# A change to a kernel

A Trainium2 kernel in raw Bass. Each change is traced through the code before it is run; then its result is given, and at the end why.

## The inputs

From the reference program:

~~~python
kernel_name = 'mk_prb_d1_jaxref_r8_18aa20'
~~~

The reference program's inputs, by name, type and shape:

~~~text
L0_attn_x: float32 [2, 1024, 256]
L0_attn_wq_down: float32 [256, 192]
L0_attn_wq_nope: float32 [192, 2048]
L0_attn_wq_rope: float32 [192, 1024]
L0_attn_wkv_down: float32 [256, 64]
L0_attn_wv_up: float32 [64, 3072]
L0_attn_wk_nope: float32 [64, 2048]
L0_attn_wk_rope: float32 [64, 1024]
L0_attn_wo: float32 [3072, 256]
L0_ffn_gate_w: float32 [32, 256]
L0_ffn_w_gate_proj: float32 [32, 96, 256]
L0_ffn_w_up_proj: float32 [32, 96, 256]
L0_ffn_w_down_proj: float32 [32, 256, 96]
~~~

## The kernel

This version passes the check below. Parts that the changes do not touch are left out, as marked.

~~~python
import numpy as np
import concourse.bass as bass
import concourse.mybir as mybir
from contextlib import ExitStack
F32 = mybir.dt.float32
F32R = mybir.dt.float32r
BF16 = mybir.dt.bfloat16
ALU = mybir.AluOpType
ACT = mybir.ActivationFunctionType
AXX = mybir.AxisListType.X
B, T, C = 2, 1024, 256
N = B * T
H, DN, DR = 16, 128, 64
D = DN + DR
QR, KVR = 192, 64
E, I, TOPK = 32, 96, 8
P = 128
NT = N // P
CH = 512
NCH = N // CH
TPC = CH // P
PAIRS = H // 2
# ... lines 23 to 25 left out
IT = E * I // P
PAIRSWAP = [x ^ 1 for x in range(32)]
def ge(engine, semaphore, value):
    if not isinstance(value, int) or value > 0:
        engine.wait_ge(semaphore, value)
def tensors(nc, ctx, specs):
    return [ctx.enter_context(nc.sbuf_tensor(name, shape, dt)) for name, shape, dt in specs]
# ... lines 33 to 36 left out
        for at, e in ((0, 1), (64, 0)):
# ... lines 38 to 40 left out
def prepare(nc, d, keep):
    ctx = ExitStack()
    with ctx:
        ident = keep["ident"]
# ... lines 45 to 49 left out
        xT, = tensors(nc, ctx, [("xT", [P, 2, N], F32)])
        ps_t = [[ctx.enter_context(nc.psum_tensor(f"ps_t{h}{k}", [P, CH], F32)) for k in range(2)] for h in range(2)]
        ps_l = [ctx.enter_context(nc.psum_tensor(f"ps_l{k}", [P, CH], F32)) for k in range(3)]
        ps_n = ctx.enter_context(nc.psum_tensor("ps_n", [P, CH], F32))
        sem = lambda name: ctx.enter_context(nc.semaphore(name))
        x_loaded = [sem(f"x_loaded{g}") for g in range(NCH)]
# ... lines 56 to 177 left out
        def _(pe):
# ... lines 179 to 188 left out
            for g in range(NCH):
# ... lines 190 to 193 left out
                for m, lows in ((2, 3), (0, 4), (1, 5)):
                    ge(pe, lo_done, 5 * (g - 1) + lows if g else 0)
                    ge(pe, hi_copied, 7 * (g - 1) + lows if g else 0)
                    for k in range(2):
                        mm = nc.tensor.matmul(ps_l[m][:, :], wl[:, k, m * P:(m + 1) * P], xT[:, k, s], start=k == 0, stop=k == 1)
                    mm.then_inc(latent_ready, 1)
                ge(pe, hi_copied, 7 * g)
                for j in range(TPC):
                    for k in range(2):
                        mm = nc.tensor.matmul(ps_n[:, j * (KVR + E):(j + 1) * (KVR + E)], xT[:, k, (g * TPC + j) * P:(g * TPC + j + 1) * P],
                                              wkg[:, k, :], start=k == 0, stop=k == 1)
                mm.then_inc(natural_ready, 1)
                if g == 1:
                    turn(3)
# ... lines 208 to 232 stand in the diff
        n = AFTER_FIRST + len(LATER) * (i - 1) + pos
        return n, n % 2
    return i * len(LATER) + (AFTER_FIRST - len(LATER) + pos), (AFTER_FIRST + pos) % 2
def misc_predecessor(i, b, name):
    if b is None:
        at = PROLOGUE.index(name) - 2
        return (0, None, PROLOGUE[at]) if at >= 0 else None
# ... lines 240 to 246 stand in the diff
    c, j = (0, k) if k < TPC else (1, k - TPC)
    return c, j, max(0, j * P - c * CH), j * P >= c * CH
RING = 3
def ring_of(k):
# ... lines 251 to 254 left out
    last = max(q for q in range(len(steps)) if q % RING == r % RING)
# ... lines 256 to 262 left out
PIECES = pieces()
NP = len(PIECES)
PIECE_AT = dict(zip([(5, 2), (5, 3)] + [(k, n) for k in (6, 7, 8, 9) for n in range(4)] + [(k, n) for k in (10, 11) for n in range(3)],
                    range(NP)))
assert len(PIECE_AT) == NP
SIDE = {(0, 0): ["QR0"], (0, 1): ["KR0"], (1, 0): ["QR1"], (1, 1): ["KR1"], (2, 0): ["Lp"], (2, 1): ["QL0"], (3, 0): ["QL1"],
# ... lines 269 to 274 stand in the diff
        khi, klo, kvn = keep["khi"], keep["klo"], keep["kvn"]
        qhi, qlo = ([[ctx.enter_context(nc.sbuf_tensor(f"q{w}{b}{e}", [P, T], F32R)) for e in range(2)] for b in range(B)]
                    for w in ("hi", "lo"))
        cosv, sinv, ident, ones, raw_a, raw_b = (keep[n] for n in ("cosv", "sinv", "ident", "ones", "raw_a", "raw_b"))
        ident16, ones16, mask16, rhi, rlo, lhi, llo = (keep[n] for n in ("ident16", "ones16", "mask16", "rhi", "rlo", "lhi", "llo"))
        rest, shifted, top, total = tensors(nc, ctx, [
# ... lines 281 to 288 stand in the diff
        yacc = keep["yacc"]
        bank = lambda name: ctx.enter_context(nc.psum_tensor(name, [P, CH], F32))
        ps_s = [bank(f"ps_s{k}") for k in range(3)]
        ps_m = [bank(f"ps_m{k}") for k in range(2)]
        ps_o = bank("ps_o")
        ps_x = [bank(f"ps_x{k}") for k in range(2)]
        sem = lambda name: ctx.enter_context(nc.semaphore(name))
        a_loaded, b_loaded = sem("a_loaded"), sem("b_loaded")
        route_step, route_exp = sem("route_step"), sem("route_exp")
        scores_ready, exp_done, pv_done = sem("scores_ready"), sem("exp_done"), sem("pv_done")
        misc_ready = sem("misc_ready")
# ... lines 300 to 305 stand in the diff
        o_copied, rec_done, on_done, ohi_done, olo_done, y_added = (sem("o_copied"), sem("rec_done"), sem("on_done"),
                                                                    sem("ohi_done"), sem("olo_done"), sem("y_added"))
# ... lines 308 to 315 stand in the diff
                return first[:, c, e, off:]
            return ring[:, ring_of(k)[0], e, off:]
        def sums(s, c, j, e):
            return (sum_pool if e else sum_dve), s * 10 + (3 + j if c else j)
        def consumed(i, b, name):
# ... lines 321 to 330 left out
            if name in ("L0", "Lp"):
                return rec_done, s * 2 + (name == "L0")
# ... lines 333 to 345 stand in the diff
                _, x = misc(i, b, name)
                last = misc_predecessor(i, b, name)
                if last is not None:
                    pe.wait_ge(*consumed(*last))
# ... lines 350 to 413 left out
            def values(s, b, k):
                c, j, off, _ = step_of(k)
                last = k in (TPC - 1, STEPS - 1)
                if j == 0:
                    ge(pe, o_copied, s * 2 + c)
                for e in range(2):
# ... lines 420 to 425 stand in the diff
                def products(out):
                    for e in range(2):
                        mm = nc.tensor.matmul(out[64 * e:64 * e + 64, :], ones[:, 0:64], first[:, c, e, :], start=True, stop=True)
                    return mm
                side(i, b, name, products)
            def project_out(i, b, name, s, c, m):
                pe.wait_ge(b_split, i * 2 + 2 if name[1] != "p" or b else i * 2)
                pe.wait_ge(olo_done, s * 2 + c + 1)
                def products(out):
                    cols = slice(m * P, (m + 1) * P)
                    nc.tensor.matmul(out[:, :], bhi[:, cols], ohi[:, :], start=True, stop=False)
                    nc.tensor.matmul(out[:, :], bhi[:, cols], olo[:, :], start=False, stop=False)
                    return nc.tensor.matmul(out[:, :], blo[:, cols], ohi[:, :], start=False, stop=True)
                side(i, b, name, products)
# ... lines 440 to 450 stand in the diff
                                elif name == "Lp":
                                    if earlier:
# ... lines 453 to 458 left out
                                elif name[0] == "Y":
                                    project_out(i, b, name, s, 0, int(name[1]))
# ... lines 461 to 467 stand in the diff
                        side_work(0)
                        scores(s, b, k, 1)
# ... lines 470 to 472 left out
                        elif earlier:
                            values(s - 1, 1 - b, STEPS - 1)
# ... lines 475 to 480 stand in the diff
                piece(0, n, 0)
# ... lines 482 to 488 stand in the diff
            for e in range(2):
                mm = nc.tensor.matmul(ps_x[n % 2][64 * e:64 * e + 64, :], ones[:, 0:64], first[:, 1, e, :], start=True, stop=True)
            mm.then_inc(misc_ready, 1)
            pe.wait_ge(olo_done, 2 * s + 2)
            for m in range(2):
                out, cols = ps_x[(n + 1 + m) % 2], slice(m * P, (m + 1) * P)
# ... lines 495 to 498 left out
        def _(act):
# ... lines 500 to 513 left out
                nc.scalar.activation(probs(k, e), ps_s[(2 * k + e) % 3][:, off:], ACT.Exp, scale=SCALE).then_inc(exp_done, 1)
            def first_free(i, b, c):
# ... lines 516 to 524 stand in the diff
                act.wait_ge(misc_ready, n + 1)
                cs = slice(c * CH, (c + 1) * CH)
                nc.scalar.activation(qhi[to_b][1][0:64, cs], ps_x[x][0:64, :], ACT.Copy).then_inc(hi_done, 1)
                nc.scalar.activation(qhi[to_b][0][64:P, cs], ps_x[x][64:P, :], ACT.Copy).then_inc(hi_done, 1)
            def rope_hi(s, c, to_b):
                cs = slice(c * CH, (c + 1) * CH)
                for g, to in ((2 * c, qhi), (2 * c + 1, khi)):
                    act.wait_ge(rope_sum, s * 4 + g + 1)
                    nc.scalar.activation(to[to_b][0][0:64, cs], t1[0:64, g, :], ACT.Copy).then_inc(hi_done, 1)
                    nc.scalar.activation(to[to_b][1][64:P, cs], t1[64:P, g, :], ACT.Copy).then_inc(hi_done, 1)
# ... lines 535 to 546 left out
            def copy_out(s, c):
                act.wait_ge(pv_done, s * U + (U if c else 8))
                ge(act, on_done, s * 2 + c)
                nc.scalar.activation(oe[:, :], ps_o[:, :], ACT.Copy).then_inc(o_copied, 1)
            def out_hi(s, c, last_y):
                act.wait_ge(on_done, s * 2 + c + 1)
                if last_y is not None:
                    act.wait_ge(misc_ready, last_y + 1)
                nc.scalar.activation(ohi[:, :], on[:, :], ACT.Copy).then_inc(ohi_done, 1)
# ... lines 556 to 567 stand in the diff
                            copy_out(s - 1, 1)
# ... lines 569 to 587 stand in the diff
            for c in range(2):
                latent_hi(0, None, c, 0)
            for c in range(2):
                rope_hi(0, c, 0)
            shift_matrix(0, 0)
# ... lines 593 to 599 stand in the diff
                n, x = misc(i, b, name)
# ... lines 601 to 603 left out
                nc.vector.tensor_tensor(t1[:, g, :], ps_x[x][:, :], cosv[:, c * CH:(c + 1) * CH], ALU.mult).then_inc(rope_in, 1)
                nc.vector.stream_shuffle(sh[:, g, :], ps_x[x][:, :], PAIRSWAP).then_inc(rope_in, 1)
            def latent_low(i, b, c, s, to_b):
                _, x = misc(i, b, f"QL{c}")
                cs = slice(c * CH, (c + 1) * CH)
                dve.wait_ge(hi_done, s * 12 + 2 * c + 2)
                nc.vector.tensor_tensor(qlo[to_b][1][0:64, cs], ps_x[x][0:64, :], qhi[to_b][1][0:64, cs].bitcast(F32),
                                        ALU.subtract).then_inc(latent_lo, 1)
                nc.vector.tensor_tensor(qlo[to_b][0][64:P, cs], ps_x[x][64:P, :], qhi[to_b][0][64:P, cs].bitcast(F32),
                                        ALU.subtract).then_inc(latent_lo, 1)
# ... lines 614 to 642 left out
            def add_probs(s, k):
                c, j, off, _ = step_of(k)
                dve.wait_ge(exp_done, s * U + 2 * k + 1)
                if j == 1:
                    dve.wait_ge(pv_done, s * U + 2 * (k - 1) + 1)
                else:
                    dve.wait_ge(*sums(s, c, j - 1, 0))
                nc.vector.tensor_tensor(first[:, c, 0, off:], first[:, c, 0, off:], probs(k, 0), ALU.add).then_inc(sum_dve, 1)
# ... lines 651 to 658 left out
            def add_out(n, x, s, b, c, m):
                dve.wait_ge(misc_ready, n + 1)
                ge(dve, y_added, s * 4 + 2 * c + m - 4)
                at = slice(b * T + c * CH, b * T + (c + 1) * CH)
                nc.vector.tensor_tensor(yacc[:, m, at], yacc[:, m, at], ps_x[x][:, :], ALU.add).then_inc(y_added, 1)
            def rope(i, b, c, s):
                for g, name in ((2 * c, f"QR{c}"), (2 * c + 1, f"KR{c}")):
                    rope_products(i, b, name, g, s)
# ... lines 667 to 695 stand in the diff
                        if k % TPC or k > TPC:
                            add_probs(s, k)
# ... lines 698 to 707 left out
            def route_weights():
# ... lines 709 to 718 left out
                for half in range(2):
                    nc.vector.tensor_tensor(w2[:, :, half * E:(half + 1) * E], rest[:, :, :],
                                            total[:, :].rearrange("p (n o) -> p n o", o=1).broadcast_to([P, NT, E]),
                                            ALU.mult).then_inc(route_step, 1)
            for c in range(2):
                rope(0, None, c, 0)
            for c in range(2):
                latent_low(0, None, c, 0, 0)
            for n in range(NP):
# ... lines 728 to 734 stand in the diff
        @block.gpsimd
        def _(pool):
            def rope_sum_of(s, g):
                c = g // 2
                pool.wait_ge(rope_in, s * 8 + 2 * g + 2)
                nc.gpsimd.tensor_tensor(sh[:, g, :], sh[:, g, :], sinv[:, c * CH:(c + 1) * CH], ALU.mult).then_inc(rope_sin, 1)
                pool.wait_ge(rope_sin, s * 4 + g + 1)
                nc.gpsimd.tensor_tensor(t1[:, g, :], t1[:, g, :], sh[:, g, :], ALU.add).then_inc(rope_sum, 1)
# ... lines 743 to 754 left out
            def add_probs(s, k):
                c, j, off, _ = step_of(k)
                pool.wait_ge(exp_done, s * U + 2 * k + 2)
                if j == 1:
                    pool.wait_ge(pv_done, s * U + 2 * (k - 1) + 2)
                else:
                    pool.wait_ge(*sums(s, c, j - 1, 1))
                nc.gpsimd.tensor_tensor(first[:, c, 1, off:], first[:, c, 1, off:], probs(k, 1), ALU.add).then_inc(sum_pool, 1)
            def out_low(s, c):
                pool.wait_ge(ohi_done, s * 2 + c + 1)
                nc.gpsimd.tensor_tensor(olo[:, :], on[:, :], ohi[:, :].bitcast(F32), ALU.subtract).then_inc(olo_done, 1)
# ... lines 766 to 779 stand in the diff
                        add_probs(s, k)
                        if k == 7:
                            out_low(s, 0)
# ... lines 783 to 789 stand in the diff
            for g in range(4):
# ... lines 791 to 823 stand in the diff
        xv = d["x"].rearrange("(n p) c -> p n c", p=P)
        ov = out.rearrange("(n p) c -> p n c", p=P)
        def tiles_loop(engine, body):
            body(0)
            with engine.Fori(1, IT // SLOTS) as i:
# ... lines 829 to 843 stand in the diff
                        sp.dma_start(xres[:, :, :], xv).then_inc(res_loaded, 16)
                    if isinstance(i, int) and r:
                        sp.wait_ge(y_final, r * TR)
                        sp.dma_start(ov[:, (r - 1) * TR:r * TR, :], yout[:, (r - 1) * TR:r * TR, :]).then_inc(stored, 16)
                tiles_loop(sp, body)
            at = (ROUNDS - 1) * TR
            for half in range(2):
                tiles = slice(at + half * (TR // 2), at + (half + 1) * (TR // 2))
                sp.wait_ge(y_final, tiles.stop)
                sp.dma_start(ov[:, tiles, :], yout[:, tiles, :]).then_inc(stored, 16)
            sp.wait_ge(stored, 16 * (ROUNDS + 1))
            for q in range(SLOTS):
# ... lines 856 to 865 stand in the diff
                pe.wait_ge(h_lo, i * (SLOTS * UNITS) + (r * UR + q * UNITS + c + 1))
                if first:
# ... lines 868 to 876 stand in the diff
                    if t % 2 == 0:
                        pe.wait_ge(y_summed, r * 4 + 2 * (t // TPC) + 2)
                        ge(pe, y_final, r * TR + t)
                    for m in range(2):
                        mm = nc.tensor.transpose(ps_t[:, (t % 2) * C + m * P:(t % 2) * C + (m + 1) * P],
                                                 yacc[:, m, r * ROUND + t * P:r * ROUND + (t + 1) * P], ident[:, :])
                    mm.then_inc(y_transposed, 1)
            for r in range(ROUNDS):
                pe.wait_ge(x_lo, 2 * r + 2)
                def body(i):
                    for q in range(SLOTS):
                        for c in range(UNITS):
                            n = i * (SLOTS * UNITS) + (r * UR + q * UNITS + c)
                            tokens = slice((r * UNITS + c) * CH, (r * UNITS + c + 1) * CH)
# ... lines 891 to 905 stand in the diff
                            elif q:
                                down(r, i, q - 1, UNITS - 1, isinstance(i, int) and q == 1)
# ... lines 908 to 915 left out
        def _(act):
# ... lines 917 to 932 stand in the diff
                        for c in range(UNITS):
                            n = i * (SLOTS * UNITS) + (r * UR + q * UNITS + c)
                            act.wait_ge(gate_ready, n + 1)
                            ge(act, h_done, n - 1)
                            nc.scalar.activation(gs[:, c, :], ps_g[:, :], ACT.Silu).then_inc(silu_done, 1)
                            if c == 0:
                                split_weights(i + (r * (IT // SLOTS) + (q == SLOTS - 1)), (q + 1) % SLOTS, i * SLOTS + (r * IT + q + 1))
                            act.wait_ge(h_done, n + 1)
                            nc.scalar.activation(hh[:, c, :], hf[:, c, :], ACT.Copy).then_inc(h_hi, 1)
                    if isinstance(i, int) and r + 1 < ROUNDS:
                        split_x(r + 1)
                tiles_loop(act, body)
        @block.vector
        def _(dve):
            def split_x(r):
# ... lines 948 to 957 stand in the diff
                    dve.wait_ge(y_transposed, r * TR + t + 2)
# ... lines 959 to 971 stand in the diff
                        for c in range(UNITS):
                            n = i * (SLOTS * UNITS) + (r * UR + q * UNITS + c)
                            dve.wait_ge(silu_done, n + 1)
                            dve.wait_ge(weights_bcast, n + 1)
                            nc.vector.tensor_tensor(gs[:, c, :], gs[:, c, :], ps_w[:, :], ALU.mult).then_inc(gated, 1)
                            dve.wait_ge(gated, n + 1)
                            dve.wait_ge(up_ready, n + 1)
                            ge(dve, h_lo, n - 1)
                            nc.vector.tensor_tensor(hf[:, c, :], gs[:, c, :], ps_u[:, :], ALU.mult).then_inc(h_done, 1)
                            if c == 0:
                                split_weights((q + 1) % SLOTS, i * SLOTS + (r * IT + q + 1))
                    if isinstance(i, int) and r + 1 < ROUNDS:
                        split_x(r + 1)
                    if isinstance(i, int) and r:
                        add_residual(r - 1)
                tiles_loop(dve, body)
                for c in range(UNITS):
                    dve.wait_ge(down_done, (r + 1) * UR - (UNITS - 1 - c))
                    for m in range(2):
                        at = slice(r * ROUND + c * CH, r * ROUND + (c + 1) * CH)
# ... lines 992 to 994 left out
        def _(pool):
            for r in range(ROUNDS):
                def body(i):
                    for q in range(SLOTS):
                        for c in range(UNITS):
                            n = i * (SLOTS * UNITS) + (r * UR + q * UNITS + c)
                            pool.wait_ge(h_hi, n + 1)
                            ge(pool, down_done, n - 1)
                            nc.gpsimd.tensor_tensor(hl[:, c, :], hf[:, c, :], hh[:, c, :].bitcast(F32), ALU.subtract).then_inc(h_lo, 1)
                tiles_loop(pool, body)
def build(nc, d, out):
# ... lines 1006 to 1022 stand in the diff
        mix(nc, d, keep, out)
def laid_out(inputs):
# ... lines 1025 to 1027 left out
    wkg = np.concatenate([wkvd, g["L0_ffn_gate_w"].T], axis=1)
    rows = lambda w: np.ascontiguousarray(w.reshape(2, P, -1).transpose(1, 0, 2))
# ... lines 1030 to 1037 stand in the diff
            q = wqn[:, h * DN:(h + 1) * DN].T
            a[p, :, 256 * e:256 * e + 192] = q
# ... lines 1040 to 1050 left out
    turned = lambda w: w.reshape(IT, P, 2, P).transpose(0, 3, 2, 1).reshape(IT, P, 2 * P)
# ... lines 1052 to 1074 left out
    d["xT"] = nc.dram_tensor("xT_scratch", [P, 2, N], F32, kind="Internal").ap()
# ... lines 1076 to 1079 left out
~~~

## The check

Each version is built for the chip and then run in the instruction-level simulator with its race detector on. The run must end, and the outputs must be finite and agree with the reference within bounds. A version can fail by a data race, a semaphore race, a deadlock, NaN or inf, wrong values, a read of memory that it has not written, or a refusal by the build. The simulator fills memory that was never written with NaN and refuses most reads of bytes that still belong to an earlier tile.

## Change 1, to the kernel above

~~~diff
--- before.py
+++ after.py
@@ -208,25 +208,35 @@
                     pe.wait_ge(xT_ready, 6)
                     pe.wait_ge(ahead_loaded, 16 * 6)
                     fold_nope(nc, keep["raw_a"], ps_t[0][0]).then_inc(folded, 1)
+ROUND = 1024
+UNITS = ROUND // CH
+SLOTS = 3
+UP_AT, DOWN_AT, SEL_AT, TW = C, 2 * C, 3 * C, 3 * C + P
 STEPS = 12
 PROLOGUE = ["QR0", "KR0", "QR1", "KR1", "QL0", "QL1"]
 STAGE = ["QR0", "KR0", "QR1", "KR1", "Lp", "QL0", "QL1", "L0", "Yp0", "Yp1", "B", "WA", "Y0", "Y1"]
-def misc_order(first):
+def misc_order(first=False, last=False):
     got = []
     for b in range(B):
         for name in STAGE:
             if (name in ("B", "WA") and b) or (first and b == 0 and name in ("Lp", "Yp0", "Yp1")):
                 continue
+            if last and (name == "WA" or (b and name in PROLOGUE)):
+                continue
             got.append((b, name))
     return got
-FIRST, LATER = misc_order(True), misc_order(False)
+FIRST, LATER, LAST = misc_order(first=True), misc_order(), misc_order(last=True)
 AFTER_FIRST = len(PROLOGUE) + len(FIRST)
+BEFORE_LAST = AFTER_FIRST + len(LATER) * (PAIRS - 2)
 def misc(i, b, name):
     if b is None:
         n = PROLOGUE.index(name)
         return n, n % 2
     if isinstance(i, int) and i == 0:
         n = len(PROLOGUE) + FIRST.index((b, name))
+        return n, n % 2
+    if isinstance(i, int) and i == PAIRS - 1:
+        n = BEFORE_LAST + LAST.index((b, name))
         return n, n % 2
     pos = LATER.index((b, name))
     if isinstance(i, int):
@@ -240,7 +250,9 @@
     if isinstance(i, int) and i == 0:
         at = FIRST.index((b, name)) - 2
         return (0, *FIRST[at]) if at >= 0 else (0, None, PROLOGUE[at])
-    at = LATER.index((b, name)) - 2
+    at = (LAST if isinstance(i, int) and i == PAIRS - 1 else LATER).index((b, name)) - 2
+    if at >= 0 and isinstance(i, int) and i == PAIRS - 1:
+        return (i, *LAST[at])
     return (i, *LATER[at]) if at >= 0 else (i - 1, *LATER[at])
 assert len(LATER) % 2 == 0
 def step_of(k):
@@ -269,6 +281,11 @@
         (4, 1): ["L0"], (5, 1): ["Yp0"], (6, 1): ["Yp1"], (7, 0): ["B"], (7, 1): ["WA"], (10, 0): ["Y0"], (10, 1): ["Y1"]}
 assert [x for at in sorted(SIDE) for x in SIDE[at]] == STAGE
 U = 2 * STEPS
+TURNS = {1: (0, 1), 4: (2, 3)}
+def is_first(i):
+    return isinstance(i, int) and i == 0
+def is_last(i, b=None):
+    return isinstance(i, int) and i == PAIRS - 1 and b in (None, B - 1)
 def attend(nc, d, keep):
     ctx = ExitStack()
     with ctx:
@@ -281,8 +298,10 @@
             ("rest", [P, NT, E], F32), ("shifted", [P, NT, E], F32), ("top", [P, NT, 8], F32), ("total", [P, NT], F32)])
         logits, w2 = keep["logits"], keep["w2"]
         bhi, blo = tensors(nc, ctx, [("bhi", [P, 256], F32R), ("blo", [P, 256], F32R)])
-        t1, sh, first, ring, shift, oe, rec, on, ohi, olo = tensors(nc, ctx, [
-            ("t1", [P, 4, CH], F32), ("sh", [P, 4, CH], F32), ("first", [P, 2, 2, CH], F32), ("ring", [P, RING, 2, CH], F32),
+        wst = keep["wst"]
+        sh = keep["xtf"][:, :, :].rearrange("p k (g c) -> p (k g) c", c=CH)
+        t1, first, ring, shift, oe, rec, on, ohi, olo = tensors(nc, ctx, [
+            ("t1", [P, 4, CH], F32), ("first", [P, 2, 2, CH], F32), ("ring", [P, RING, 2, CH], F32),
             ("shift", [P, 2, 2, CH], BF16), ("oe", [P, CH], F32), ("rec", [P, CH], F32), ("on", [P, CH], F32),
             ("ohi", [P, CH], F32R), ("olo", [P, CH], F32R)])
         nm0, nm1, nm1c = tensors(nc, ctx, [("nm0", [P, 8], F32), ("nm1", [P, 2, 8], F32), ("nm1c", [P, 8], F32)])
@@ -300,6 +319,7 @@
         piece_ready, piece_max, halves_joined = sem("piece_ready"), sem("piece_max"), sem("halves_joined")
         shift0_done, shift1_done = sem("shift0_done"), sem("shift1_done")
         a_split, b_split = keep["a_split"], sem("b_split")
+        w_transposed = sem("w_transposed")
         rope_in, rope_sin, rope_sum = sem("rope_in"), sem("rope_sin"), sem("rope_sum")
         hi_done, latent_lo, rope_lo = sem("hi_done"), sem("latent_lo"), sem("rope_lo")
         sum_pool, sum_dve = sem("sum_pool"), sem("sum_dve")
@@ -308,8 +328,9 @@
         block = ctx.enter_context(nc.Block())
         def pairs_loop(engine, body):
             body(0)
-            with engine.Fori(1, PAIRS) as i:
+            with engine.Fori(1, PAIRS - 1) as i:
                 body(i)
+            body(PAIRS - 1)
         def probs(k, e):
             c, j, off, _ = step_of(k)
             if j == 0:
@@ -333,13 +354,22 @@
             return y_added, (s * 4 + int(name[1]) + 1 if name[1] != "p" else (s - 1) * 4 + 2 + int(name[2]) + 1)
         @block.sync
         def _(sp):
-            with sp.Fori(0, PAIRS) as i:
+            with sp.Fori(0, PAIRS - 1) as i:
                 sp.wait_ge(a_split, i * 4 + 4)
                 sp.dma_start(raw_a[:, :], d["a"][i + 1]).then_inc(a_loaded, 16)
                 sp.wait_ge(b_split, i * 2 + 2)
                 sp.dma_start(raw_b[:, :], d["b"][i + 1]).then_inc(b_loaded, 16)
-            sp.wait_ge(a_loaded, 16 * PAIRS)
-            sp.wait_ge(b_loaded, 16 * PAIRS)
+            sp.wait_ge(a_loaded, 16 * (PAIRS - 1))
+            sp.wait_ge(b_loaded, 16 * (PAIRS - 1))
+            sp.wait_ge(rope_sum, 4 * B * PAIRS)
+            sp.dma_start(keep["xtf"][:, :, :], d["xT"][:, :, 0:ROUND]).then_inc(keep["xT_loaded"], 16)
+            sp.wait_ge(a_split, 4 * PAIRS)
+            sp.wait_ge(rope_in, 8 * B * PAIRS)
+            for q in range(2):
+                sp.dma_start(keep["raw"][q], d["e"][q]).then_inc(keep["w_loaded"][q], 16)
+            sp.wait_ge(keep["xT_loaded"], 16)
+            for q in range(2):
+                sp.wait_ge(keep["w_loaded"][q], 16)
         @block.tensor
         def _(pe):
             def side(i, b, name, products):
@@ -420,6 +450,14 @@
                     pe.wait_ge(exp_done, s * U + 2 * k + e + 1)
                     nc.tensor.matmul(ps_o[64 * e:64 * e + 64, off:], kvn[:, b * 8 + j, :], probs(k, e),
                                      start=j == 0, stop=last).then_inc(pv_done, 1)
+            def turn_weights(chunks):
+                pe.wait_ge(route_step, 2 * NT + 6)
+                pe.wait_ge(piece_max, B * PAIRS * NP)
+                for g in chunks:
+                    ge(pe, keep["w_lo"], g - 1)
+                    for j in range(TPC):
+                        mm = nc.tensor.transpose(ps_m[g % 2][0:2 * E, j * P:(j + 1) * P], w2[:, g * TPC + j, :], ident[:, :])
+                    mm.then_inc(w_transposed, 1)
             def row_sums(i, b, name, s, c):
                 for e in range(2):
                     pe.wait_ge(*sums(s, c, 7 if c else 3, e))
@@ -440,11 +478,13 @@
             def body(i):
                 for b in range(B):
                     s = i * 2 + b
-                    earlier = b == 1 or not isinstance(i, int)
+                    earlier = b == 1 or not is_first(i)
                     p = i + 1 if b else i
                     for k in range(STEPS):
                         def side_work(half):
                             for name in SIDE.get((k, half), ()):
+                                if is_last(i) and (name == "WA" or (b and name in PROLOGUE)):
+                                    continue
                                 if name in ("B", "WA"):
                                     if b == 0:
                                         fold_b(i, b) if name == "B" else fold_a(i, b, i + 1)
@@ -461,7 +501,7 @@
                                 else:
                                     project(i, b, name, p, 1 - b)
                         def maxima(slot):
-                            if (k, slot) in PIECE_AT:
+                            if (k, slot) in PIECE_AT and not is_last(i, b):
                                 piece(s + 1, PIECE_AT[k, slot], 1 - b)
                         scores(s, b, k, 0)
                         maxima(0)
@@ -475,6 +515,8 @@
                         maxima(2)
                         side_work(1)
                         maxima(3)
+                        if is_last(i, b) and k in TURNS:
+                            turn_weights(TURNS[k])
             for name in PROLOGUE:
                 project(0, None, name, 0, 0)
             for n in range(NP):
@@ -482,7 +524,7 @@
             pairs_loop(pe, body)
             s = 2 * PAIRS - 1
             values(s, 1, STEPS - 1)
-            n = AFTER_FIRST + len(LATER) * (PAIRS - 1)
+            n = BEFORE_LAST + len(LAST)
             for e in range(2):
                 pe.wait_ge(*sums(s, 1, 7, e))
             pe.wait_ge(y_added, s * 4 + 2)
@@ -516,9 +558,9 @@
                 if c == 0:
                     if b == 1:
                         act.wait_ge(misc_ready, misc(i, 0, "L0")[0] + 1)
-                    elif not isinstance(i, int):
+                    elif not is_first(i):
                         act.wait_ge(misc_ready, misc(i, 0, "QR0")[0] - 2)
-                elif b == 1 or not isinstance(i, int):
+                elif b == 1 or not is_first(i):
                     act.wait_ge(misc_ready, misc(i, b, "Lp")[0] + 1)
             def latent_hi(i, b, c, to_b):
                 n, x = misc(i, b, f"QL{c}")
@@ -556,12 +598,12 @@
             def body(i):
                 for b in range(B):
                     s = i * 2 + b
-                    earlier = b == 1 or not isinstance(i, int)
+                    earlier = b == 1 or not is_first(i)
                     for k in range(STEPS):
                         if k in (0, TPC):
                             first_free(i, b, k // TPC)
                         exponent(s, k, 0)
-                        if k == 3:
+                        if k == 3 and not is_last(i, b):
                             latent_hi(i, b, 0, 1 - b)
                         exponent(s, k, 1)
                         if k == 0 and earlier:
@@ -569,19 +611,30 @@
                         if k == 1:
                             shift_matrix(s, 1)
                         if k == 3:
-                            latent_hi(i, b, 1, 1 - b)
-                            rope_hi(s + 1, 0, 1 - b)
+                            if not is_last(i, b):
+                                latent_hi(i, b, 1, 1 - b)
+                                rope_hi(s + 1, 0, 1 - b)
                             if earlier:
                                 last = misc(i, 0, "Y1")[0] if b else misc(i, 0, "QR0")[0] - 1
                                 out_hi(s - 1, 1, last)
                         if k == 4:
                             copy_out(s, 0)
-                        if k == 5:
+                        if k == 5 and not is_last(i, b):
                             rope_hi(s + 1, 1, 1 - b)
                         if k == 7:
                             out_hi(s, 0, misc(i, b, "Yp1")[0] if earlier else None)
-                        if k == 8:
+                        if k == 8 and not is_last(i, b):
                             shift_matrix(s + 1, 0)
+                        if is_last(i, b) and k - 1 in TURNS:
+                            for g in TURNS[k - 1]:
+                                act.wait_ge(w_transposed, g + 1)
+                                nc.scalar.activation(wst[0:2 * E, g * CH:(g + 1) * CH], ps_m[g % 2][0:2 * E, :], ACT.Copy).then_inc(keep["w_hi"], 1)
+                        if is_last(i, b) and k in (6, 7):
+                            act.wait_ge(keep["xT_loaded"], 16)
+                            nc.scalar.activation(keep["xhi"][k - 6][:, 0:ROUND], keep["xtf"][:, k - 6, :], ACT.Copy).then_inc(keep["x_hi"], 1)
+                        if is_last(i, b) and k == 8:
+                            act.wait_ge(keep["w_loaded"][0], 16)
+                            nc.scalar.activation(keep["whi"][0], keep["raw"][0], ACT.Copy).then_inc(keep["expert_hi"], 1)
                         if k == 6 and b == 0 and not earlier:
                             act.wait_ge(route_step, NT + 1)
                             nc.scalar.activation(shifted[:, :, :], shifted[:, :, :], ACT.Exp).then_inc(route_exp, 1)
@@ -593,7 +646,7 @@
             pairs_loop(act, body)
             s = 2 * PAIRS - 1
             copy_out(s, 1)
-            out_hi(s, 1, AFTER_FIRST + len(LATER) * (PAIRS - 1) - 1)
+            out_hi(s, 1, BEFORE_LAST + len(LAST) - 1)
         @block.vector
         def _(dve):
             def rope_products(i, b, name, g, s):
@@ -667,29 +720,33 @@
             def body(i):
                 for b in range(B):
                     s = i * 2 + b
-                    earlier = b == 1 or not isinstance(i, int)
+                    earlier = b == 1 or not is_first(i)
                     for k in range(STEPS):
                         if k == 0:
                             join_halves(s)
-                        if k < 2:
+                        if k < 2 and not is_last(i, b):
                             rope(i, b, k, s + 1)
                         if k == 2 and earlier:
                             normalise(*misc(i, b, "Lp"), s - 1, 1)
-                        if k == 3:
-                            latent_low(i, b, 0, s + 1, 1 - b)
-                        if k == 4:
-                            latent_low(i, b, 1, s + 1, 1 - b)
+                        if k in (3, 4) and not is_last(i, b):
+                            latent_low(i, b, k - 3, s + 1, 1 - b)
+                        if is_last(i, b) and k - 2 in TURNS:
+                            for g in TURNS[k - 2]:
+                                at = slice(g * CH, (g + 1) * CH)
+                                dve.wait_ge(keep["w_hi"], g + 1)
+                                nc.vector.tensor_tensor(wst[E:2 * E, at], ps_m[g % 2][E:2 * E, :], wst[E:2 * E, at].bitcast(F32),
+                                                        ALU.subtract).then_inc(keep["w_lo"], 1)
                         if k == 7 and b == 0:
                             split_b(i, b)
-                        if k == 4 and isinstance(i, int):
+                        if k == 4 and is_first(i):
                             route_weights() if b else route_choice()
                         for slot in range(4):
-                            if (k, slot) in PIECE_AT:
+                            if (k, slot) in PIECE_AT and not is_last(i, b):
                                 maximum(s + 1, PIECE_AT[k, slot])
                             if slot == 2:
                                 if k in (5, 6) and earlier:
                                     add_out(*misc(i, b, f"Yp{k - 5}"), s - 1, 1 - b, 1, k - 5)
-                                if k == 7 and b == 0:
+                                if k == 7 and b == 0 and not is_last(i):
                                     split_a(i, b, i + 1)
                             if k == 10 and slot in (0, 2):
                                 add_out(*misc(i, b, f"Y{slot // 2}"), s, b, 0, slot // 2)
@@ -728,7 +785,7 @@
                 maximum(0, n)
             pairs_loop(dve, body)
             s = 2 * PAIRS - 1
-            n = AFTER_FIRST + len(LATER) * (PAIRS - 1)
+            n = BEFORE_LAST + len(LAST)
             normalise(n, n % 2, s, 1)
             for m in range(2):
                 add_out(n + 1 + m, (n + 1 + m) % 2, s, 1, 1, m)
@@ -766,14 +823,17 @@
             def body(i):
                 for b in range(B):
                     s = i * 2 + b
-                    earlier = b == 1 or not isinstance(i, int)
-                    rope_sum_of(s + 1, 0)
-                    rope_sum_of(s + 1, 1)
-                    add_probs(s, 1)
-                    rope_sum_of(s + 1, 2)
-                    add_probs(s, 2)
-                    rope_sum_of(s + 1, 3)
-                    add_probs(s, 3)
+                    earlier = b == 1 or not is_first(i)
+                    if is_last(i, b):
+                        nc.gpsimd.memset(wst[2 * E:P, :].bitcast(F32), 0.0).then_inc(keep["zeroed"], 1)
+                        pool.wait_ge(keep["zeroed"], 1)
+                    else:
+                        rope_sum_of(s + 1, 0)
+                        rope_sum_of(s + 1, 1)
+                    for k in range(1, TPC):
+                        add_probs(s, k)
+                        if k < 3 and not is_last(i, b):
+                            rope_sum_of(s + 1, k + 1)
                     if earlier:
                         out_low(s - 1, 1)
                     for k in range(TPC + 1, STEPS):
@@ -783,7 +843,15 @@
                             before = (olo_done, s * 2 + 1)
                         else:
                             before = sums(s, 1, k - TPC, 1)
-                        if k in (5, 6, 8, 9):
+                        if is_last(i, b) and k in (8, 9):
+                            pool.wait_ge(keep["x_hi"], k - 7)
+                            nc.gpsimd.tensor_tensor(keep["xlo"][k - 8][:, 0:ROUND], keep["xtf"][:, k - 8, :],
+                                                    keep["xhi"][k - 8][:, 0:ROUND].bitcast(F32), ALU.subtract).then_inc(keep["x_lo"], 1)
+                        if is_last(i, b) and k == 10:
+                            pool.wait_ge(keep["expert_hi"], 1)
+                            nc.gpsimd.tensor_tensor(keep["wlo"][0], keep["raw"][0][:, 0:SEL_AT], keep["whi"][0][:, 0:SEL_AT].bitcast(F32),
+                                                    ALU.subtract).then_inc(keep["expert_lo"], 1)
+                        if k in (5, 6, 8, 9) and not is_last(i, b):
                             rope_low(s + 1, k - 5 if k < 7 else k - 6, 1 - b, before)
             for g in range(4):
                 rope_sum_of(0, g)
@@ -791,33 +859,30 @@
                 rope_low(0, g, 0, (rope_sum, 4))
             pairs_loop(pool, body)
             out_low(2 * PAIRS - 1, 1)
-ROUND = 1024
-UNITS = ROUND // CH
-SLOTS = 3
-UP_AT, DOWN_AT, SEL_AT, TW = C, 2 * C, 3 * C, 3 * C + P
 def mix(nc, d, keep, out):
     ctx = ExitStack()
     with ctx:
         yacc, w2, ident = keep["yacc"], keep["w2"], keep["ident"]
-        xtf, xhi, xlo, wst, xres, yout = tensors(nc, ctx, [
-            ("xtf", [P, 2, ROUND], F32), ("xhi", [P, 2, N], F32R), ("xlo", [P, 2, N], F32R), ("wst", [P, N], F32R),
+        xtf, xhi, xlo, wst = (keep[name] for name in ("xtf", "xhi", "xlo", "wst"))
+        raw, whi, wlo = (list(keep[name]) for name in ("raw", "whi", "wlo"))
+        for held, name, width, dt in ((raw, "raw", TW, F32), (whi, "whi", TW, F32R), (wlo, "wlo", SEL_AT, F32R)):
+            for q in range(len(held), SLOTS):
+                held.append(ctx.enter_context(nc.sbuf_tensor(f"{name}{q}", [P, width], dt))[:, :])
+        xres, yout = tensors(nc, ctx, [
             ("xres", [P, NT, C], F32), ("yout", [P, NT, C], F32)])
-        raw, whi, wlo, gs, hf, hh, hl = tensors(nc, ctx, [
-            ("raw", [P, SLOTS, TW], F32), ("whi", [P, SLOTS, TW], F32R), ("wlo", [P, SLOTS, SEL_AT], F32R),
+        gs, hf, hh, hl = tensors(nc, ctx, [
             ("gs", [P, 2, CH], F32), ("hf", [P, 2, CH], F32), ("hh", [P, 2, CH], F32R), ("hl", [P, 2, CH], F32R)])
         bank = lambda name: ctx.enter_context(nc.psum_tensor(name, [P, CH], F32))
         ps_y = [[bank(f"ps_y{m}{c}") for c in range(UNITS)] for m in range(2)]
         ps_g, ps_u, ps_w, ps_t = bank("ps_g"), bank("ps_u"), bank("ps_w"), bank("ps_tr")
         sem = lambda name: ctx.enter_context(nc.semaphore(name))
-        x_loaded, res_loaded, w_loaded = sem("xT_loaded"), sem("res_loaded"), [sem(f"w_loaded{q}") for q in range(SLOTS)]
-        w_transposed, w_hi, w_lo = sem("w_transposed"), sem("w_hi"), sem("w_lo")
-        zeroed, x_hi, x_lo, expert_hi, expert_lo = sem("zeroed"), sem("x_hi"), sem("x_lo"), sem("expert_hi"), sem("expert_lo")
+        x_loaded, res_loaded, w_loaded = keep["xT_loaded"], sem("res_loaded"), keep["w_loaded"]
+        x_hi, x_lo, expert_hi, expert_lo, w_lo, zeroed = (keep[n] for n in ("x_hi", "x_lo", "expert_hi", "expert_lo", "w_lo", "zeroed"))
         weights_bcast, gate_ready, up_ready, silu_done, gated, h_done, h_hi, h_lo, down_done = (
             sem("weights_bcast"), sem("gate_ready"), sem("up_ready"), sem("silu_done"), sem("gated"), sem("h_done"),
             sem("h_hi"), sem("h_lo"), sem("down_done"))
         y_summed, y_transposed, y_final, stored = sem("y_summed"), sem("y_transposed"), sem("y_final"), sem("stored")
         block = ctx.enter_context(nc.Block())
-        turned = lambda g: (ps_t, ps_g, ps_u, ps_w)[g]
         UR = IT * UNITS
         ROUNDS = N // ROUND
         TR = ROUND // P
@@ -829,15 +894,13 @@
                 body(i)
         @block.sync
         def _(sp):
-            for q in range(SLOTS):
-                sp.dma_start(raw[:, q, :], d["e"][q]).then_inc(w_loaded[q], 16)
-                if q == 0:
-                    sp.dma_start(xtf[:, :, :], d["xT"][:, :, 0:ROUND]).then_inc(x_loaded, 16)
+            for q in range(2, SLOTS):
+                sp.dma_start(raw[q], d["e"][q]).then_inc(w_loaded[q], 16)
             for r in range(ROUNDS):
                 def body(i):
                     for q in range(SLOTS):
                         sp.wait_ge(expert_lo, i * SLOTS + (r * IT + q + 1))
-                        sp.dma_start(raw[:, q, :], d["e"][i * SLOTS + (q + SLOTS)]).then_inc(w_loaded[q], 16)
+                        sp.dma_start(raw[q], d["e"][i * SLOTS + (q + SLOTS)]).then_inc(w_loaded[q], 16)
                     if isinstance(i, int) and r + 1 < ROUNDS:
                         sp.wait_ge(x_lo, 2 * (r + 1))
                         sp.dma_start(xtf[:, :, :], d["xT"][:, :, (r + 1) * ROUND:(r + 2) * ROUND]).then_inc(x_loaded, 16)
@@ -856,10 +919,6 @@
                 sp.wait_ge(w_loaded[q], 16 * (1 + ROUNDS * (IT // SLOTS)))
         @block.tensor
         def _(pe):
-            for g in range(NCH):
-                for j in range(TPC):
-                    mm = nc.tensor.transpose(turned(g)[0:2 * E, j * P:(j + 1) * P], w2[:, g * TPC + j, :], ident[:, :])
-                mm.then_inc(w_transposed, 1)
             pe.wait_ge(w_lo, NCH)
             pe.wait_ge(zeroed, 1)
             def down(r, i, q, c, first):
@@ -868,9 +927,9 @@
                     ge(pe, y_summed, r * 4)
                 for m in range(2):
                     cols = slice(DOWN_AT + m * P, DOWN_AT + (m + 1) * P)
-                    nc.tensor.matmul(ps_y[m][c][:, :], whi[:, q, cols], hh[:, c, :], start=first, stop=False, skip_group_check=True)
-                    nc.tensor.matmul(ps_y[m][c][:, :], whi[:, q, cols], hl[:, c, :], start=False, stop=False, skip_group_check=True)
-                    mm = nc.tensor.matmul(ps_y[m][c][:, :], wlo[:, q, cols], hh[:, c, :], start=False, stop=True, skip_group_check=True)
+                    nc.tensor.matmul(ps_y[m][c][:, :], whi[q][:, cols], hh[:, c, :], start=first, stop=False, skip_group_check=True)
+                    nc.tensor.matmul(ps_y[m][c][:, :], whi[q][:, cols], hl[:, c, :], start=False, stop=False, skip_group_check=True)
+                    mm = nc.tensor.matmul(ps_y[m][c][:, :], wlo[q][:, cols], hh[:, c, :], start=False, stop=True, skip_group_check=True)
                 mm.then_inc(down_done, 1)
             def turn_back(r):
                 for t in range(TR):
@@ -891,15 +950,15 @@
                             if c == 0:
                                 pe.wait_ge(expert_lo, i * SLOTS + (r * IT + q + 1))
                             ge(pe, gated, n)
-                            nc.tensor.matmul(ps_w[:, :], whi[:, q, SEL_AT:TW], wst[:, tokens], start=True, stop=True).then_inc(weights_bcast, 1)
+                            nc.tensor.matmul(ps_w[:, :], whi[q][:, SEL_AT:TW], wst[:, tokens], start=True, stop=True).then_inc(weights_bcast, 1)
                             for out_ps, w0, done in ((ps_g, 0, gate_ready), (ps_u, UP_AT, up_ready)):
                                 if done is up_ready:
                                     ge(pe, h_done, n)
                                 for k in range(2):
                                     cols = slice(w0 + k * P, w0 + (k + 1) * P)
-                                    nc.tensor.matmul(out_ps[:, :], whi[:, q, cols], xhi[:, k, tokens], start=k == 0, stop=False)
-                                    nc.tensor.matmul(out_ps[:, :], whi[:, q, cols], xlo[:, k, tokens], start=False, stop=False)
-                                    mm = nc.tensor.matmul(out_ps[:, :], wlo[:, q, cols], xhi[:, k, tokens], start=False, stop=k == 1)
+                                    nc.tensor.matmul(out_ps[:, :], whi[q][:, cols], xhi[k][:, tokens], start=k == 0, stop=False)
+                                    nc.tensor.matmul(out_ps[:, :], whi[q][:, cols], xlo[k][:, tokens], start=False, stop=False)
+                                    mm = nc.tensor.matmul(out_ps[:, :], wlo[q][:, cols], xhi[k][:, tokens], start=False, stop=k == 1)
                                 mm.then_inc(done, 1)
                             if c:
                                 down(r, i, q, c - 1, isinstance(i, int) and q == 0)
@@ -917,16 +976,11 @@
             def split_x(r):
                 act.wait_ge(x_loaded, 16 * (r + 1))
                 for k in range(2):
-                    nc.scalar.activation(xhi[:, k, r * ROUND:(r + 1) * ROUND], xtf[:, k, :], ACT.Copy).then_inc(x_hi, 1)
+                    nc.scalar.activation(xhi[k][:, r * ROUND:(r + 1) * ROUND], xtf[:, k, :], ACT.Copy).then_inc(x_hi, 1)
             def split_weights(turn, q, n):
                 act.wait_ge(w_loaded[q], turn * 16 + 16)
                 ge(act, down_done, n * UNITS - UNITS * (SLOTS - 1))
-                nc.scalar.activation(whi[:, q, :], raw[:, q, :], ACT.Copy).then_inc(expert_hi, 1)
-            for g in range(NCH):
-                act.wait_ge(w_transposed, g + 1)
-                nc.scalar.activation(wst[0:2 * E, g * CH:(g + 1) * CH], turned(g)[0:2 * E, :], ACT.Copy).then_inc(w_hi, 1)
-            split_weights(0, 0, 0)
-            split_x(0)
+                nc.scalar.activation(whi[q], raw[q], ACT.Copy).then_inc(expert_hi, 1)
             for r in range(ROUNDS):
                 def body(i):
                     for q in range(SLOTS):
@@ -948,10 +1002,10 @@
                 for k in range(2):
                     dve.wait_ge(x_hi, 2 * r + k + 1)
                     at = slice(r * ROUND, (r + 1) * ROUND)
-                    nc.vector.tensor_tensor(xlo[:, k, at], xtf[:, k, :], xhi[:, k, at].bitcast(F32), ALU.subtract).then_inc(x_lo, 1)
+                    nc.vector.tensor_tensor(xlo[k][:, at], xtf[:, k, :], xhi[k][:, at].bitcast(F32), ALU.subtract).then_inc(x_lo, 1)
             def split_weights(q, n):
                 dve.wait_ge(expert_hi, n + 1)
-                nc.vector.tensor_tensor(wlo[:, q, :], raw[:, q, 0:SEL_AT], whi[:, q, 0:SEL_AT].bitcast(F32), ALU.subtract).then_inc(expert_lo, 1)
+                nc.vector.tensor_tensor(wlo[q], raw[q][:, 0:SEL_AT], whi[q][:, 0:SEL_AT].bitcast(F32), ALU.subtract).then_inc(expert_lo, 1)
             def add_residual(r):
                 dve.wait_ge(res_loaded, 16)
                 for t in range(0, TR, 2):
@@ -959,13 +1013,6 @@
                     for h in range(2):
                         n = r * TR + t + h
                         nc.vector.tensor_tensor(yout[:, n, :], xres[:, n, :], ps_t[:, h * C:(h + 1) * C], ALU.add).then_inc(y_final, 1)
-            nc.vector.memset(wst[2 * E:P, :].bitcast(F32), 0.0).then_inc(zeroed, 1)
-            for g in range(NCH):
-                at = slice(g * CH, (g + 1) * CH)
-                dve.wait_ge(w_hi, g + 1)
-                nc.vector.tensor_tensor(wst[E:2 * E, at], turned(g)[E:2 * E, :], wst[E:2 * E, at].bitcast(F32), ALU.subtract).then_inc(w_lo, 1)
-            split_weights(0, 0)
-            split_x(0)
             for r in range(ROUNDS):
                 def body(i):
                     for q in range(SLOTS):
@@ -1006,17 +1053,28 @@
     ctx = ExitStack()
     with ctx:
         keep = {}
-        for name, shape, dt in (("ident", [P, P], F32), ("w2", [P, NT, 2 * E], F32), ("yacc", [P, 2, N], F32)):
+        for name, shape, dt in (("ident", [P, P], F32), ("w2", [P, NT, 2 * E], F32), ("yacc", [P, 2, N], F32),
+                                ("q1hi", [P, N], F32R), ("q1lo", [P, N], F32R), ("q2", [P, N], F32R), ("kv", [P, N], F32R),
+                                ("keys0", [P, 4, T], F32R), ("xtf", [P, 2, ROUND], F32),
+                                ("cosv", [P, T], F32), ("raw_a", [P, 1024], F32)):
             keep[name] = ctx.enter_context(nc.sbuf_tensor(name, shape, dt))
+        keep["xhi"], keep["xlo"] = (keep["q1hi"], keep["q1lo"]), (keep["q2"], keep["kv"])
+        keep["wst"] = keep["keys0"][:, 0:2, :].rearrange("p k n -> p (k n)")
+        keep["raw"] = [keep[name][:, 0:TW] for name in ("raw_a", "cosv")]
+        keep["whi"], keep["wlo"] = [keep["keys0"][:, 2, 0:TW]], [keep["keys0"][:, 3, 0:SEL_AT]]
+        assert T >= TW and N == 2 * T
+        for name in ("xT_loaded", "x_hi", "x_lo", "expert_hi", "expert_lo", "w_hi", "w_lo", "zeroed"):
+            keep[name] = ctx.enter_context(nc.semaphore(name))
+        keep["w_loaded"] = [ctx.enter_context(nc.semaphore(f"w_loaded{q}")) for q in range(SLOTS)]
         with ExitStack() as inner:
-            for name, shape, dt in (("q1hi", [P, N], F32R), ("q1lo", [P, N], F32R), ("q2", [P, N], F32R), ("kv", [P, N], F32R),
-                                    ("kvn", [P, NT, KVR], F32), ("logits", [P, NT, E], F32), ("cosv", [P, T], F32), ("sinv", [P, T], F32),
-                                    ("ones", [P, P], F32), ("raw_mask", [P, P], F32), ("raw_a", [P, 1024], F32), ("raw_b", [96, 1280], F32),
+            for name, shape, dt in (("kvn", [P, NT, KVR], F32), ("logits", [P, NT, E], F32), ("sinv", [P, T], F32),
+                                    ("ones", [P, P], F32), ("raw_mask", [P, P], F32), ("raw_b", [96, 1280], F32),
                                     ("ident16", [P, P], BF16), ("ones16", [P, P], BF16), ("mask16", [P, P], BF16),
                                     ("rhi", [P, 384], F32R), ("rlo", [P, 384], F32R), ("lhi", [P, 256], F32R), ("llo", [P, 256], F32R)):
                 keep[name] = inner.enter_context(nc.sbuf_tensor(name, shape, dt))
             for w in ("khi", "klo"):
-                keep[w] = [[inner.enter_context(nc.sbuf_tensor(f"{w}{b}{e}", [P, T], F32R)) for e in range(2)] for b in range(B)]
+                keep[w] = [[keep["keys0"][:, 2 * (w == "klo") + e, :] for e in range(2)]]
+                keep[w] += [[inner.enter_context(nc.sbuf_tensor(f"{w}{b}{e}", [P, T], F32R)) for e in range(2)] for b in range(1, B)]
             keep["a_split"] = inner.enter_context(nc.semaphore("a_split"))
             prepare(nc, d, keep)
             attend(nc, d, keep)
@@ -1030,8 +1088,8 @@
     wqn, wkn = g["L0_attn_wq_nope"], g["L0_attn_wk_nope"]
     wqr, wkr = g["L0_attn_wq_rope"], g["L0_attn_wk_rope"]
     wvu, wo = g["L0_attn_wv_up"], g["L0_attn_wo"]
-    a = np.zeros((PAIRS + 1, P, 1024), np.float32)
-    b = np.zeros((PAIRS + 1, 96, 1280), np.float32)
+    a = np.zeros((PAIRS, P, 1024), np.float32)
+    b = np.zeros((PAIRS, 96, 1280), np.float32)
     for p in range(PAIRS):
         for e in range(2):
             h = 2 * p + e
~~~

### Trace

1. Hunks in order.
- Constants move up; `misc_order` gains LAST, BEFORE_LAST; `misc` and `misc_predecessor` gain a last-pair branch.
- TURNS, `is_first`, `is_last`; `sh` becomes a view of `xtf`; semaphore `w_transposed`.
- `pairs_loop` peels pair 7. SP loads a and b seven times, then `xtf`, `raw[0]`, `raw[1]`.
- PE: `turn_weights` into `ps_m`; side work and pieces skipped in the last pair.
- ACT: copies into `wst`, `xhi`, `whi[0]`. DVE: low half of `wst`. Pool: memset of `wst`, `xlo`, `wlo[0]`.
- `mix`: prologue removed, `raw`/`whi`/`wlo` become lists.
- `build`: `xhi`/`xlo` alias q1hi, q1lo, q2, kv; `wst`, `whi[0]`, `wlo[0]` alias keys0 (khi[0], klo[0]); `raw` aliases raw_a, cosv. Host arrays have 8 rows.

2. Misc numbering. LATER has 14+12=26 entries, FIRST 23, AFTER_FIRST 29, BEFORE_LAST 29+26·6=185. LAST has 13+6=19: for b=1 Lp 198, L0 199, Yp0 200, Yp1 201, Y0 202, Y1 203; the tail starts at 204. PE skips exactly the names LAST omits. Pair 6 QR0 is 29+26·5=159, the loop form gives 156+3=159. The predecessor of (1,Lp) is LAST[11]=(0,Y0), index 196, same bank parity. Tail n=204 uses ps_x[0], last read by Y0 (202), which `y_added >= s*4+2`=62 covers.

3. End counts. Rope sets 0..15 run, so `rope_sum` reaches 64 and `rope_in` 128, as SP asks. Pieces: 16·NP with NP=24, matching `B*PAIRS*NP`. `a_split`: the loop's first wait of 4 implies 4 from prepare, plus 7 splits gives 32=4·PAIRS. `d["a"][i+1]` reaches row 7 of 8. `route_step >= 2*NT+6`=38 cannot be counted; those lines are left out.

4. SP's loads. `xtf` overwrites `sh`. Its last readers are Pool's adds, each incrementing `rope_sum`; `rope_sum >= 64` closes it. `cosv` is read by `rope_products`, covered by `rope_in >= 128`. `raw_a` is covered by `a_split >= 32`. TW=896 fits in 1024 columns.

5. `ps_m`. Its last readers are the maxima, covered by `piece_max >= 384`. Chunks 2 and 3 wait `w_lo >= 1, 2`, and each DVE subtract waits `w_hi`, so ACT and DVE never share a bank at once. Deadlock? PE turns 0,1 at k=1; ACT copies at k=2; DVE subtracts at k=3; PE at k=4 waits `w_lo >= 2`. DVE before k=3 needs Lp (PE k=2) and exp steps up to 2. No cycle forms.

6. `wst` over khi[0][0..1], `whi[0]` over klo[0][0]. Last PE readers are the scores of s=14. ACT's copies come after `exponent(15,2,1)`, whose wait is left out but reads ps_s and so follows a scores matmul of s=15; the Trainium skill, TensorE page, states matmuls end in program order. ACT wrote khi[0] itself in `rope_hi`, consumed by those scores. Closed for ACT; DVE follows through `w_hi`.

7. Pool's memset of `wst[64:128]`: khi[0][0] and khi[0][1], partitions 64–127, all 2048 columns. It is the first Pool instruction of (i=7, b=1), with no wait in front:
`nc.gpsimd.memset(wst[2 * E:P, :].bitcast(F32), 0.0)`.
Which PE reads must precede it? The scores of s=14 read khi[0][e]; head 1 carries its rope key in 64:128 (`to[to_b][1][64:P, cs]`), and head 0 its latent part there, matching `qhi[..][0][64:P]`. The last Pool waits before it are in `add_probs(14, 11)`, among them `exp_done >= 14·24+22+2`=360. That is the exp of the final score (k=11, e=1) of s=14, so every score of s=14 has ended. `rope_low` at k=9 precedes this. Pieces at s=14 serve `1 - b`=1, not keys of batch 0. The pieces of s=13 that read khi[0] come earlier on PE. The wait at k=11 blocks the queue before the memset, so the write-after-read is closed by 360.

8. Memset against other writers. ACT writes `wst[0:64]`, DVE `wst[32:64]`; disjoint from 64:128. The earlier ACT write `rope_hi(14, c, 0)` into 64:128 precedes the scores of s=14, hence `exp_done` 360. `mix` reads after `zeroed >= 1` and `w_lo >= 4`. The DVE subtract has one PSUM and one SBUF input, both from partition 32; legal. Pool is given an fp32 view in SBUF, which it may write.

9. `xhi` over q1hi, q1lo. Who reads them last? The projections of s=14 for pair 7, batch 1, on PE before the scores of s=15. ACT writes at k=6,7 after `exponent(15,6,1)` and `xT_loaded >= 16`. If the B fold read these tensors, it too is at s=14. Closed by PE order.

10. `xlo` over q2 and kv. Pool writes at k=8,9 after `x_hi` and `add_probs(15,k)`. Does `kv` have readers in s=15? `values` reads `kvn`; scores appear to read qhi, qlo, khi, klo, their lines left out. Columns 0:1024 hold batch 0 tokens, while s=15 is batch 1, so even such a reader would be disjoint. Pool reads `xtf` after `x_hi`, which follows `xT_loaded`; Pool's earlier writes to `sh` precede the DMA by `rope_sum`.

11. `wlo[0]` over klo[0][1]. Earlier writer `rope_low(14,…,0)` on Pool, read by the scores of s=14. The new write waits `expert_hi >= 1`, after `w_loaded[0] >= 16`. All three operands are SBUF, 768 columns. The F32R output on Pool mirrors `olo` and `hl`, with a bitcast input. `whi[0]` is [128,896] from `raw[0]` [128,896].

12. ACT stall at k=6 on `xT_loaded`: needs `rope_sum` 64, reached in s=14 k≤2. SP first needs `b_split >= 14` at i=6 and `a_split >= 28`, both reached by pair 6. `w_loaded` needs `a_split` 32 from `split_a(6,0,7)`. All arrive earlier.

13. Shared waits removed in the last step. DVE at s=15 drops rope, between `join_halves` and `normalise`, and latent_low. `add_probs` keeps its own waits. `consumed` for (1,Lp) and later names uses `y_added` and `rec_done`, whose counts are unchanged. ACT `first_free(7,0,0)`: QR0=185, waits 183, as the loop form 26·7+3−2 did. `shift_matrix(15,1)` stays with `join_halves(15)`; their bodies are left out.

14. `mix`. `x_hi`, `x_lo` enter at 2, `expert_hi`, `expert_lo` at 1, `x_loaded` and `w_loaded[0..1]` at 16, provided the semaphores keep their values across blocks; `a_split` is relied on that way from prepare into attend. SP loads slot 2 only; final counts 16·(1+2·8) hold. The removed transposes used ps_t, ps_g, ps_u, ps_w, which now have no earlier reader. Removed waits `w_transposed`, `w_hi` have no remaining use. `split_x(1)` writes columns 1024:2048 before `x_lo >= 4`. keys0 columns: `wst` 0:2048, `whi[0]` from 2048, `wlo[0]` from 3072, disjoint.

15. Space. In attend, `xtf` (8 KiB) replaces `sh` (8 KiB) and keys0 replaces four 4 KiB tensors. Prepare now also holds `xtf`, 8 KiB more; its total cannot be formed. `mix` reuses kept tensors; PSUM counts are unchanged at 8 banks each.

16. Weighing. No printed line yields a certain fault. The riskiest access is the unguarded Pool memset over khi[0], closed by `exp_done >= 360` in the preceding `add_probs(14, 11)`. Left open are the value 38 for `route_step` and prepare's extra 8 KiB. The version should pass.

Verdict before the run: it passes the check (chance of passing: 66 in 100).

### Result

The version failed with a data race.

~~~text
RaceCondition: Serialization hazard (Pool instruction with Q7 core 4 writing SBUF partitions 64-79 then Pool instruction with Q7 core 0 writing SBUF partitions 64-79): the earlier instruction is Pool instruction #441 and engine Pool is only synchronized with Pool instructions through #440 when the current instruction issues; two Q7 cores both reading, or both writing, the same 16 SBUF partitions at the same time can corrupt data and hang the Pool engine (seen on trn2 hardware). Make the Pool engine wait for the earlier instruction's completion before it issues the current one.
Earlier instruction:
I-5715 :  PL TensorTensor wait:S[sum_pool]>=149 out=[dt.float32@first_set+1920:[[2048, 128], [1, 128]]] in=[dt.float32@first_set+1920:[[2048, 128], [1, 128]], dt.float32@ring_set+896:[[3072, 128], [1, 128]]] op=AluOpType.add  update:S[sum_pool]++1
Current instruction:
I-5716 :  PL Memset out=[dt.float32@keys0_set+262144:[[4096, 64], [1, 2048]]] mode=Const constant=0  update:S[zeroed]++1
~~~

## Trying a fix

The earlier instruction is `add_probs(14, 11)`: its wait is `sums(14, 1, 6, 1)`, 14*10+3+6 = 149, and 1920 in `first` is 3*512+384. That wait synchronizes Pool through #440, not with #441, the addition itself. The added memset of `wst[2 * E:P, :]` follows at once and starts at partition 64. Q7 cores are counted from the operand's start, so its core 0 takes 64-79, which core 4 may still be writing in the addition; the bytes differ, the partitions do not. Formerly `rope_sum_of`, starting at partition 0, stood there. Step 7 checked only PE reads; `exp_done` 360 precedes the addition. The repair waits for #441's own increment, `sum_pool >= 150`, before the memset. Behind it `zeroed` already waits; the added `xlo` and `wlo` subtractions span 128 partitions.

~~~diff
--- before.py
+++ after.py
@@ -826,4 +826,5 @@
                     earlier = b == 1 or not is_first(i)
                     if is_last(i, b):
+                        pool.wait_ge(*sums(s - 1, 1, TPC - 1 + TPC, 1))
                         nc.gpsimd.memset(wst[2 * E:P, :].bitcast(F32), 0.0).then_inc(keep["zeroed"], 1)
                         pool.wait_ge(keep["zeroed"], 1)
~~~

With s = 15 the new wait is `sum_pool >= 14*10+3+7` = 150, exactly the increment of `add_probs(14, 11)`. All its contributors precede the wait on Pool, so it adds no deadlock, and it uses no space. The hazard closes in front; `zeroed` closes it behind. The remaining risk is a second fault hidden so far in the last step, most likely in `turn_weights`, the aliased tensors or the counts carried into `mix`. That risk is moderate. Chance of passing: 82 in 100.

The patched version passed the check.

The run confirms the cause: one added wait, with everything else unchanged, passed the check, though the patched version was not run on a chip. `TPC - 1 + TPC` is 7, so the count is the increment of `add_probs(14, 11)`. The patch cures the fault and gives up only the overlap between that addition and the memset. The second fault that the forecast feared did not show.

## Why change 1 failed

The deciding rule comes from the message: two Q7 cores must not both read, or both write, the same 16 partitions at once, even in different tensors. The Trainium skill, "GPSIMD Engine Reference", states that consecutive Pool instructions are no barrier between cores.

In the passing kernel this memset ran on DVE in `mix`, so it had no Q7 cores. The message reports corruption and hangs on trn2 from this pattern; this version on a chip is not run.

The trace in hindsight. Step 7 noted the memset "with no wait in front", but asked only "Which PE reads must precede it?" and ended "closed by 360". The 360 is right and orders the memset after the scores of s=14, but it says nothing about completion of the Pool instruction directly in front.

Step 8 looked at other accesses of `wst` and step 13 listed no Pool neighbours. Step 16 stretched the true write-after-read closure of step 7 to the whole access, which is false, so its "should pass" and the verdict are false too. Its "No printed line yields a certain fault" is false as well: the Pool `add_probs`, the end of Pool's loop over `k` and the memset are all printed, and no wait for the addition's completion stands between them.

Two printed signs pointed to the fault. The printed `rope_low` calls receive a count that Pool itself increments, such as `sums(s, 1, k - TPC, 1)`. And `pool.wait_ge(keep["zeroed"], 1)` guards the side after the memset, while the side before had nothing until the patched version.

To carry over. When a change lets a Pool instruction follow another whose operands start at a different partition (here 64 after 0), work out which Q7 core takes which 16 partitions in each. Where different cores would both read, or both write, the same 16 partitions, check that Pool waits for the earlier instruction's completion before it issues the later one, even if the tensors differ. A wait in front of the preceding instruction does not show that it has finished.
